# A change to a kernel

A Trainium2 kernel in raw Bass. Each change is traced through the code before it is run; then its result is given, and at the end why.

## The kernel

This version passes the check below. Parts that the changes do not touch are left out, as marked.

~~~python
from contextlib import ExitStack
import concourse.bass as bass
import numpy as np
from concourse import mybir
F32 = mybir.dt.float32
F16 = mybir.dt.float16
BF16 = mybir.dt.bfloat16
ALU = mybir.AluOpType
ACT = mybir.ActivationFunctionType
AX_X = mybir.AxisListType.X
P = 128
B, S, D = 32, 64, 128
HEADS, HD = 16, 8
HIDDEN = 512
EXPERTS, ED = 8, 512
CT = 512
# ... lines 17 to 20 left out
G = 4
VW = 2 * (HD + 1)
NB = P // S
STREAMS = range(2)
TS = TILES // 2
# ... lines 26 to 49 stand in the diff
    return SPLITS.index(name) + 1
class Core:
    pass
def build(nc, ins, out):
# ... lines 54 to 61 left out
def allocate(nc, ctx):
    k = Core()
    def sb(name, shape, dt=F32):
        return ctx.enter_context(nc.sbuf_tensor(name, shape, dt))
    def bank(name, width):
        return ctx.enter_context(nc.psum_tensor(name, [P, width], F32))
    def sem(name):
        return ctx.enter_context(nc.semaphore(name))
# ... lines 70 to 75 stand in the diff
    k.w1c = sb("w1c", [P, 3, 2, HIDDEN], F16)
# ... lines 77 to 83 stand in the diff
    k.causalb = sb("causalb", [P, S], BF16)
    k.blockb = sb("blockb", [P, P], BF16)
    k.b2 = sb("b2", [EXPERTS, P])
    k.sel = sb("sel", [S, EXPERTS, P], F16)
# ... lines 88 to 90 left out
    k.scal = sb("scal", [P, 8])
    k.qs = sb("qs", [P, G, CT], F16)
# ... lines 93 to 97 left out
    k.x0 = sb("x0", [P, TILES, D])
    k.xh = sb("xh", [P, 2, CT], F16)
    k.ch = sb("ch", [P, 2, CT], F16)
    k.qh = sb("qh", [P, 2, CT], F16)
    k.kh = sb("kh", [P, 2, CT], F16)
    k.kh1 = sb("kh1", [P, 2, CT], F16)
    k.oh = sb("oh", [P, 2, CT], F16)
    k.xqh = sb("xqh", [P, 3, 2, CT], F16)
# ... lines 106 to 108 left out
    k.pt = sb("pt", [P, 2, 2, 2, PAIRS * P // 2], F16)
# ... lines 110 to 116 left out
    k.x1 = sb("x1", [P, TILES, D])
    k.x2 = sb("x2", [P, TILES, D])
    k.x6 = sb("x6", [P, TILES, D])
    k.xr = sb("xr", [P, TILES, D])
    k.st = sb("st", [P, TILES, 6])
# ... lines 122 to 127 left out
    k.gl = sb("gl", [P, TILES, EXPERTS])
    k.ge = sb("ge", [P, TILES, EXPERTS])
    k.gm = sb("gm", [P, 4, TILES])
    k.g = sb("g", [P, TILES, EXPERTS])
# ... lines 132 to 138 stand in the diff
    k.pS, k.pT, k.pG, k.pZ, k.pY = bank("pS", 1024), bank("pT", 1024), bank("pG", 1024), bank("pZ", 512), bank("pY", 512)
    k.w_in = sem("w_in")
    k.w_made = sem("w_made")
    k.w_pool = sem("w_pool")
    k.w_act = sem("w_act")
# ... lines 144 to 146 left out
    k.base_a = sem("base_a")
# ... lines 148 to 151 left out
    k.h_hi = sem("h_hi")
    k.h_lo_v = sem("h_lo_v")
    k.h_lo_p = sem("h_lo_p")
# ... lines 155 to 160 left out
    k.m_ln_aggr = sem("m_ln_aggr")
    k.m_ln_pool = sem("m_ln_pool")
    k.m_ln_rstd = sem("m_ln_rstd")
# ... lines 164 to 173 stand in the diff
    k.stack_k2 = sems("stack_k2")
    k.bank_filled = sems("bank_filled")
    k.hi_done = sems("hi_done")
    k.lo_done = sems("lo_done")
    k.values_hi = sems("values_hi")
    k.values_lo = sems("values_lo")
    k.scores = sems("scores")
# ... lines 181 to 192 left out
    k.base_done = sems("base_done")
# ... lines 194 to 233 left out
def shared_buffers(nc, k):
# ... lines 235 to 237 left out
    k.x3 = k.x5 = k.x1
    k.x4 = k.x2
    k.ot = k.z
    k.xa, k.base, k.xq = k.xb, k.om, k.om
    k.th, k.hid, k.hq = ([t[:, s, i, :] for s in STREAMS] for t, i in ((k.sx, 0), (k.sx, 1), (k.pr, 0)))
    k.hqb = [k.pt[:, s, 0, 0, :].bitcast(BF16) for s in STREAMS]
# ... lines 244 to 252 stand in the diff
    def const(name):
        o, n = CONSTS[name]
        return k.consts[:, o:o + n]
# ... lines 256 to 261 left out
    def w(name):
        i = WEIGHTS.index(name)
        return k.wp[:, 0, i * P:(i + 1) * P], k.wp[:, 1, i * P:(i + 1) * P]
    k.const, k.row, k.col, k.w = const, row, col, w
def prologue(nc, k, ins):
    with ExitStack() as ctx:
# ... lines 268 to 274 stand in the diff
        t1, t2 = k.sx[:, 1, 0, :], k.sx[:, 1, 1, :]
        u1, u2, u3 = k.pr[:, 0, 0, :], k.pr[:, 0, 1, :], k.r[:, 1, :]
        cb = k.z[0:1].rearrange("p t d -> p (t d)")
        ws = k.am[:].rearrange("p a b -> p (a b)")
        seltmp = k.pr[0:S, 1, :, :].rearrange("p a b -> p (a b)")
        with nc.Block() as block:
            @block.sync
            def _(sp):
                sp.dma_start(st_w1, ins["w1c"]).then_inc(k.w_in, 16)
                sp.dma_start(st_w2, ins["w2c"]).then_inc(k.w_in, 16)
                sp.dma_start(k.rows[:], ins["rows"].partition_broadcast(P)).then_inc(k.w_in, 16)
                for j in range(3):
                    sp.dma_start(conv[j], ins["conv"][j * HIDDEN:(j + 1) * HIDDEN].partition_broadcast(P)
                                 ).then_inc(k.w_in, 16)
                sp.dma_start(cb, ins["convb"]).then_inc(k.w_in, 16)
                sp.dma_start(k.consts[:], ins["consts"]).then_inc(k.w_in, 16)
                sp.dma_start(k.cols[:], ins["cols"]).then_inc(k.w_in, 16)
# ... lines 292 to 304 stand in the diff
            @block.gpsimd
            def _(pool):
                pool.memset(k.onesf[:], 1.0).then_inc(k.w_pool, 1)
# ... lines 308 to 311 left out
                pool.memset(k.xqh[:], 0.0).then_inc(k.w_pool, 1)
# ... lines 313 to 315 left out
                for n, v in enumerate(k.vb):
                    pool.memset(v[0:S, :, :, HD:HD + 1], 1.0).then_inc(k.w_pool, 1)
                    pool.memset(v[S:P, :, :, VW - 1:VW], 1.0).then_inc(k.w_pool, 1)
            @block.vector
            def _(dve):
                done = [0]
                def step(ins_):
# ... lines 323 to 329 stand in the diff
                step(nc.vector.tensor_copy(k.causalb[:], k.const("causal")))
# ... lines 331 to 336 stand in the diff
                step(nc.vector.tensor_tensor(k.convb[32:33, :], cb, k.convb[0:1, :], ALU.subtract))
                step(nc.vector.tensor_reduce(ws[:, 0:1], st_w1, AX_X, ALU.add, apply_absolute_value=True))
                step(nc.vector.tensor_reduce(ws[:, 1:2], st_w2, AX_X, ALU.add, apply_absolute_value=True))
# ... lines 340 to 344 left out
                for i, (src, t) in enumerate(((st_w1, t1), (st_w2, t2))):
# ... lines 346 to 350 left out
                    else:
                        step(nc.vector.tensor_scalar(k.w2q[:].rearrange("p b m -> p (b m)"), t, 1.0, None, ALU.min))
                for j, u in enumerate((u1, u2, u3)):
# ... lines 354 to 360 stand in the diff
                    step(nc.vector.memset(t[:].rearrange("p g j t -> p (g j t)").bitcast(F32), 0.0))
# ... lines 362 to 368 stand in the diff
    scale_sha = float(D) ** -0.5
    pY = k.pY[:]
    def toks(ap, s):
        return ap[..., s * ST:(s + 1) * ST]
    def own(s):
        return slice(s * TS, (s + 1) * TS)
    def tiles(ap):
        return ap.rearrange("p (t m) -> p t m", m=P)
    def flat(ap):
        return ap.rearrange("p a b -> p (a b)")
    def bank_s(s):
        return k.pS[:, 512 * s:512 * s + 512]
    def bank_t(s):
# ... lines 382 to 404 stand in the diff
        return bank, dst[:, 0, s * ST:(s + 1) * ST], dst[:, 1, s * ST:(s + 1) * ST], bias
    def up_bank(u):
        return (k.pZ[:], bank_s(0), bank_s(1))[u % 3]
# ... lines 408 to 412 left out
    with nc.Block() as block:
        @block.sync
        def _(sp):
            for s in STREAMS:
                sp.dma_start(k.xT[s], ins["xT"][:, bass.ds(chunk * CT + s * ST, ST)]).then_inc(k.in_xT[s], 16)
                sp.dma_start(k.cT[s], ins["cT"][:, bass.ds(chunk * CT + s * ST, ST)]).then_inc(k.in_cT[s], 16)
            for s in STREAMS:
                src = at(xs_d, chunk)[:, SEQS * s:SEQS * s + SEQS]
# ... lines 421 to 437 stand in the diff
                for twin in range(2):
                    sp.dma_start(dst[twin], toks(hl[:], s)).then_inc(spread[s], 16)
                sp.wait_ge(spread[s], 32)
# ... lines 441 to 457 stand in the diff
        @block.tensor
        def _(pe):
            ident = k.const("ident")
            def mm(o, a, b, start, stop):
                return nc.tensor.matmul(o, a, b, start=start, stop=stop)
            def mm3(o, a, b, start=True, stop=True):
                mm(o, a[0], b[0], start, False)
                mm(o, a[0], b[1], False, False)
                return mm(o, a[1], b[0], False, stop)
            def hl(t, s, i=None):
                lo = s * ST + (i or 0) * P
                n = ST if i is None else P
# ... lines 470 to 475 stand in the diff
                last.then_inc(k.bank_filled[s], 1)
            def transpose_tiles(src, bank, s):
                for i in range(TS):
                    last = nc.tensor.transpose(tiles(bank)[:, i, :], src[:, i, :], ident)
                last.then_inc(k.bank_filled[s], 1)
            def values(n, bank, s):
                for b in range(SEQS):
                    tok = slice(s * ST + b * S, s * ST + (b + 1) * S)
                    for h in range(2):
                        wv = [w.rearrange("p (a h d) -> p h a d", a=PAIRS, h=2)[:, h] for w in k.w(f"v{n}")]
                        last = mm3(bank[S * h:S * h + S, b * S:(b + 1) * S], (k.ch[:, 0, tok], k.ch[:, 1, tok]), wv)
                last.then_inc(k.bank_filled[s], 1)
            def scores(m, s, i):
# ... lines 489 to 493 left out
                for b in range(NB):
                    lo = s * ST + t * P + b * S
                    for g in range(2):
                        last = nc.tensor.matmul(bank_s(s)[S * b:S * b + S, 256 * g:256 * g + 256],
# ... lines 498 to 500 left out
            def transpose_probs(m, s, i):
# ... lines 502 to 505 left out
                for p in range(PAIRS // 2):
                    last = nc.tensor.transpose(bank_t(s)[:, p * P:(p + 1) * P], k.pr[:, s, n % 2, p * P:(p + 1) * P],
                                               ident)
                last.then_inc(k.probs_T[s], 1)
            def attend(m, s, i):
# ... lines 511 to 514 left out
                for b in range(NB):
                    for p in range(PAIRS // 2):
# ... lines 517 to 521 left out
                        last = nc.tensor.matmul(o[:, 0:VW], k.pt[:, s, n % 2, 1, tok], v[:, 0:VW],
                                                start=False, stop=True, skip_group_check=True)
                last.then_inc(k.attended[s], 1)
            def multi_head(m, stack_k):
# ... lines 526 to 532 stand in the diff
                            scores(m, s, i)
                    for s in STREAMS:
                        if 1 <= i <= STEPS:
# ... lines 536 to 539 left out
            def single_head_scores(n, s):
                pe.wait_ge(k.lo_done[s], split(f"sk{n}"))
                bank = bank_s(s)[:, 0:ST]
                mm(bank, k.identb[:], k.blockb[:, None, :].to_broadcast([P, TS, P]), True, True)
                for i in range(TS):
                    q, key = hl(k.qh, s, i), hl(k.kh, s, i)
                    for a, b in ((0, 0), (0, 1), (1, 0)):
                        last = nc.tensor.matmul(tiles(bank)[:, i, :], q[a], key[b], start=False, stop=(a == 1),
                                                skip_group_check=True)
                last.then_inc(k.bank_filled[s], 1)
# ... lines 550 to 552 left out
            def single_head_attend(n, s):
                pe.wait_ge(k.lo_done[s], split(f"sp{n}"))
                for i in range(TS):
                    last = mm3(tiles(bank_g(s)[:, 0:ST])[:, i, :], hl(k.vh, s, i), hl(k.pth, s, i))
                last.then_inc(k.bank_filled[s], 1)
            def single_head_out(n, s, wo):
                pe.wait_ge(k.lo_done[s], split(f"so{n}"))
# ... lines 560 to 582 stand in the diff
            for s in STREAMS:
                pe.wait_ge(k.ln_done[s], TS)
# ... lines 585 to 593 stand in the diff
                transpose_tiles(k.om[:, own(s)], bank_g(s)[:, 0:ST], s)
            for s in STREAMS:
                pe.wait_ge(k.lo_done[s], split("o1"))
                project_tiles(k.w("o1"), k.oh, bank_t(s)[:, 0:ST], s)
# ... lines 598 to 600 left out
            def conv(s, i):
# ... lines 602 to 604 left out
                for tap in range(3):
                    wt = [k.w1c[:, tap, c, :] for c in (0, 1)]
                    last = mm3(bank_s(s), hl(k.xqh[:, tap], s, i), wt, start=False, stop=(tap == 2))
                last.then_inc(k.conv_done[s], 1)
            def down_ternary(s, i):
# ... lines 610 to 613 left out
                for b in range(HB):
                    last = nc.tensor.transpose(hb[:, b * P:(b + 1) * P], k.hqb[s][:, b * P:(b + 1) * P], k.identb[:])
# ... lines 616 to 619 left out
                for b in range(HB):
                    last = mm(bank_g(s)[:, i * P:(i + 1) * P], k.hqT[s][:, b, :], k.w2q[:, b, :], b == 0, b == HB - 1)
# ... lines 622 to 640 left out
                project_tiles(k.w("rv"), k.xh, bank_g(s)[:, 0:ST], s)
# ... lines 642 to 647 left out
            for s in STREAMS:
                single_head_out(0, s, "ro")
            for s in STREAMS:
                pe.wait_ge(k.ln_done[s], 4 * TS)
# ... lines 652 to 660 stand in the diff
                transpose_tiles(k.om[:, own(s)], bank_g(s)[:, 0:ST], s)
            for s in STREAMS:
                pe.wait_ge(k.lo_done[s], split("o2"))
                project_tiles(k.w("o2"), k.oh, bank_t(s)[:, 0:ST], s)
# ... lines 665 to 667 left out
            for s in STREAMS:
                pe.wait_ge(k.lo_done[s], split("x5"))
                project("fq", k.xh, bank_s(s)[:, 0:ST], s)
                project("fk", k.xh, bank_t(s)[:, 0:ST], s)
                project_tiles(k.w("fv"), k.xh, bank_g(s)[:, 0:ST], s)
# ... lines 673 to 683 left out
            for s in STREAMS:
                pe.wait_ge(k.lo_done[s], split("x6"))
                for i in range(TS):
                    last = mm3(bank_t(s)[:, i * EXPERTS:(i + 1) * EXPERTS], hl(k.x6h, s, i),
                               (k.wg[:, 0, :], k.wg[:, 1, :]))
                last.then_inc(k.bank_filled[s], 1)
            def up(e, j):
# ... lines 691 to 699 left out
                cols = slice((EB * e + j) * P, (EB * e + j + 1) * P)
                mm3(up_bank(u), (k.w1e[:, 0, cols], k.w1e[:, 1, cols]), (k.x6h[:, 0, :], k.x6h[:, 1, :])
                    ).then_inc(k.up_done, 1)
            def gates_T(s):
                pe.wait_ge(k.gate_v[s], 6)
                for i in range(TS):
                    last = nc.tensor.transpose(bank_g(s)[0:EXPERTS, i * P:(i + 1) * P], k.g[:, s * TS + i, :], ident)
                last.then_inc(k.bank_filled[s], 1)
            def down(e):
# ... lines 709 to 714 left out
                for j in range(EB):
                    cols = slice((EB * e + j) * P, (EB * e + j + 1) * P)
                    h = k.hh[:, e % 2, j, :, :]
                    last = mm3(pY, (k.w2e[:, 0, cols], k.w2e[:, 1, cols]), (h[:, 0, :], h[:, 1, :]),
# ... lines 719 to 734 left out
            for t in range(TILES):
                last = nc.tensor.transpose(tiles(pY)[:, t, :], k.acc[:, t * P:(t + 1) * P], ident)
            last.then_inc(k.y_T, 1)
        @block.scalar
        def _(act):
            def hi(name, s):
                bank, dst, _, bias = split_of(name, s)
                act.wait_ge(k.bank_filled[s], filled(name))
                if bias is None:
                    i = nc.scalar.copy(dst, bank)
                else:
                    i = nc.scalar.activation(dst, bank, ACT.Identity, bias=k.col(bias))
                i.then_inc(k.hi_done[s], 1)
# ... lines 748 to 753 stand in the diff
                    c = h * (HD + 1)
                    nc.scalar.copy(o[S * h:S * h + S, :, c:c + HD], src).then_inc(k.values_hi[s], 1)
            def probs_hi(m, s, i):
# ... lines 757 to 760 left out
                nc.scalar.copy(k.pt[:, s, n % 2, 0, :], bank_t(s)).then_inc(k.probs_hi[s], 1)
# ... lines 762 to 786 left out
            def single_head(n):
                for s in STREAMS:
                    act.wait_ge(k.s_shift[s], n + 1)
                    nc.scalar.activation(flat(k.sp[s]), flat(k.ssx[s]), ACT.Exp, scale=scale_sha).then_inc(k.s_exp[s], 1)
                hi_both(f"sp{n}")
                hi_both(f"so{n}")
            for s in STREAMS:
                act.wait_ge(k.in_xT[s], 16)
                nc.scalar.copy(k.xh[:, 0, s * ST:(s + 1) * ST], k.xT[s]).then_inc(k.hi_done[s], 1)
# ... lines 796 to 819 stand in the diff
            def hidden_int(s, i):
                act.wait_ge(k.h_magic[s], i + 1)
                if i:
                    act.wait_ge(k.h_T[s], i)
                nc.scalar.activation(k.hqb[s], k.hq[s], ACT.Identity, bias=k.scal[:, 2:3]).then_inc(k.h_int[s], 1)
            def tanh(s, i):
                act.wait_ge(k.conv_done[s], i + 1)
                nc.scalar.activation(k.th[s], bank_s(s), ACT.Tanh).then_inc(k.tanh_done[s], 1)
            def hidden_T(s, i):
# ... lines 829 to 831 left out
                nc.scalar.copy(flat(k.hqT[s]), bank_t(s)[:, 0:256].bitcast(BF16)).then_inc(k.h_copied[s], 1)
# ... lines 833 to 843 left out
            for s in STREAMS:
                act.wait_ge(k.rope_done[s], 1)
                nc.scalar.copy(k.qh[:, 0, s * ST:(s + 1) * ST], k.rc[s]).then_inc(k.hi_done[s], 1)
            for s in STREAMS:
                act.wait_ge(k.rope_done[s], 2)
                act.wait_ge(k.stack_k2[s], 64)
                nc.scalar.copy(k.kh[:, 0, s * ST:(s + 1) * ST], k.rc[s]).then_inc(k.hi_done[s], 1)
# ... lines 851 to 857 stand in the diff
            for s in STREAMS:
                hi("sq1", s)
                hi("sk1", s)
                act.wait_ge(k.v_biased[s], 1)
                nc.scalar.copy(k.vh[:, 0, s * ST:(s + 1) * ST], k.ra[s]).then_inc(k.hi_done[s], 1)
            single_head(1)
            hi_both("x6")
            for s in STREAMS:
                act.wait_ge(k.gate_v[s], 3)
                nc.scalar.activation(flat(k.ge[:, own(s)]), flat(k.gl[:, own(s)]), ACT.Exp).then_inc(k.gate_e[s], 1)
            def relu(e, j):
                u, n = (EB + 1) * e + j, EB * e + j
                act.wait_ge(k.up_done, u + 1)
                if j == EB:
                    if e > 1:
# ... lines 873 to 882 stand in the diff
                    if (e, j) == (0, EB):
                        for s in STREAMS:
                            src = bank_g(s)[0:EXPERTS, 0:ST]
                            act.wait_ge(k.bank_filled[s], filled("gt"))
                            nc.scalar.copy(k.gT[:, s * ST:(s + 1) * ST], src).then_inc(k.gT_f32[s], 1)
                            nc.scalar.copy(k.gTh[0:EXPERTS, s * ST:(s + 1) * ST], src).then_inc(k.gT_hi[s], 1)
                    relu(e, j)
        @block.vector
        def _(dve):
            V = nc.vector
            def lo(name, s):
                bank, h, l, bias = split_of(name, s)
                dve.wait_ge(k.hi_done[s], split(name))
# ... lines 896 to 899 left out
                i.then_inc(k.lo_done[s], 1)
            def lo_both(name):
                for s in STREAMS:
                    lo(name, s)
            def lo_of(t, src, name, s):
# ... lines 905 to 913 stand in the diff
                                    ALU.subtract).then_inc(k.values_lo[s], 1)
            def row_max(m, s, i):
                n = STEPS * m + i
                dve.wait_ge(k.scores[s], n + 1)
# ... lines 918 to 943 left out
            def out_norm(m, s, t):
# ... lines 945 to 948 left out
                dst = k.osum[:, s, :] if m == 0 else k.om[:, s * TS + t, :]
# ... lines 950 to 996 left out
            def single_head(n, dst, base):
# ... lines 998 to 1009 left out
                for s in STREAMS:
                    dve.wait_ge(k.s_max[s], 2 * n + 2)
                    V.reciprocal(k.sm[:, 2, own(s)], k.sm[:, 1, own(s)]).then_inc(k.s_recip[s], 1)
                lo_both(f"sp{n}")
                lo_both(f"so{n}")
                for s in STREAMS:
                    dve.wait_ge(k.bank_filled[s], filled(f"sy{n}"))
# ... lines 1017 to 1019 left out
                    for i in range(TS):
                        t = s * TS + i
                        V.scalar_tensor_tensor(dst[:, t, :], tiles(bank_t(s)[:, 0:ST])[:, i, :], k.sm[:, 2, t:t + 1],
                                               base[:, t, :], ALU.mult, ALU.add).then_inc(k.z_done[s], 1)
            for s in STREAMS:
# ... lines 1025 to 1049 stand in the diff
            layernorm(1, k.x2, lambda s: (k.z_done[s], 1))
            for s in STREAMS:
                dve.wait_ge(k.ln_done[s], 2 * TS)
# ... lines 1053 to 1058 left out
            for s in STREAMS:
                dve.wait_ge(k.q_scale[s], 1)
                V.reciprocal(k.am[:, 2, own(s)], k.am[:, 1, own(s)]).then_inc(k.q_scale[s], 1)
# ... lines 1062 to 1124 left out
            for n, name in enumerate(("rqs", "rks")):
                cos = k.const("cos")[:, None, :].to_broadcast([P, SEQS, S])
                sin = k.const("sin")[:, None, :].to_broadcast([P, SEQS, S])
                for s in STREAMS:
                    bank = (bank_s, bank_t)[n](s)
# ... lines 1130 to 1132 left out
                    V.tensor_tensor(by_seq(k.ra[s]), by_seq(bank[:, 0:ST]), cos, ALU.mult).then_inc(k.rope_a[s], 1)
                    V.tensor_tensor(by_seq(k.rb[s]), by_seq(bank[:, ST:2 * ST]), sin, ALU.mult).then_inc(k.rope_a[s], 1)
                for s in STREAMS:
                    dve.wait_ge(k.rope_a[s], 2 * n + 2)
                    if n:
                        dve.wait_ge(k.lo_done[s], split("sq0"))
                    V.tensor_tensor(k.rc[s], k.ra[s], k.rb[s], ALU.add).then_inc(k.rope_done[s], 1)
                for s in STREAMS:
                    dve.wait_ge(k.rope_done[s], n + 1)
                    lo_of((k.qh, k.kh)[n], k.rc[s], ("sq0", "sk0")[n], s)
            lo_both("sv0")
# ... lines 1144 to 1150 stand in the diff
            layernorm(4, k.x5, lambda s: (k.z_done[s], 2 + 2 * TS))
            lo_both("x5")
            for s in STREAMS:
                lo("sq1", s)
                lo("sk1", s)
                dve.wait_ge(k.bank_filled[s], filled("sv1"))
                V.tensor_tensor(tiles(k.ra[s]), tiles(bank_g(s)[:, 0:ST]),
                                k.row("fv")[:, None, :].to_broadcast([P, TS, D]), ALU.add).then_inc(k.v_biased[s], 1)
# ... lines 1159 to 1183 left out
            def weigh(e):
                dve.wait_ge(k.down_e, e + 1)
                dve.wait_ge(k.up_read, (EB + 1) * (e + 1))
                if e:
                    dve.wait_ge(k.acc_done, e)
                V.tensor_tensor(k.ym[:], pY, k.gB[:, e % 2, :], ALU.mult).then_inc(k.y_scaled, 1)
            for n in range(EXPERTS * EB):
                e, j = n // EB, n % EB
# ... lines 1192 to 1201 stand in the diff
                        src = bank_g(s)[0:EXPERTS, 0:ST]
                        dve.wait_ge(k.gT_hi[s], 1)
                        V.tensor_tensor(k.gTh[32:32 + EXPERTS, s * ST:(s + 1) * ST], src,
                                        k.gTh[0:EXPERTS, s * ST:(s + 1) * ST], ALU.subtract).then_inc(k.gT_lo[s], 1)
# ... lines 1206 to 1213 left out
            V.tensor_tensor(flat(k.ot[:]), pY, flat(k.xr[:]), ALU.add).then_inc(k.m_sum, 1)
# ... lines 1215 to 1225 left out
        def _(pool):
            Q = nc.gpsimd
# ... lines 1228 to 1249 left out
            for s in STREAMS:
                pool.wait_ge(k.z_done[s], 2 + 3 * TS)
                Q.tensor_tensor(k.xr[:, own(s)], k.x5[:, own(s)], k.x6[:, own(s)], ALU.add).then_inc(k.xr_done[s], 1)
            def add_up(e):
# ... lines 1254 to 1256 left out
                else:
                    pool.wait_ge(k.acc_init, 1)
                Q.tensor_tensor(k.acc[:], k.acc[:], k.ym[:], ALU.add).then_inc(k.acc_done, 1)
# ... lines 1260 to 1266 stand in the diff
            add_up(EXPERTS - 1)
            pool.wait_ge(k.m_ln_aggr, TILES)
            Q.tensor_scalar(k.ve[:], k.mv[:, :, 1], EPS, None, ALU.add).then_inc(k.m_ln_pool, 1)
            pool.wait_ge(k.m_ln_pool, 1)
            Q.tensor_tensor(k.rstd[:], k.ve[:], k.half[:], ALU.pow).then_inc(k.m_ln_rstd, 1)
def _constants():
# ... lines 1273 to 1280 left out
    inv = (1.0 / np.float32(10000.0) ** (np.arange(0, D, 2, dtype=np.float32) / np.float32(D))).astype(np.float32)
    ang = np.outer(np.arange(S, dtype=np.float32), inv).astype(np.float32)
    c[:, 448:512] = np.repeat(np.cos(ang).T, 2, axis=0)
# ... lines 1284 to 1289 stand in the diff
    return c, sel.reshape(S, EXPERTS * P)
def kernel(**inputs):
    from concourse import bacc
    from concourse.bass_utils import run_bass_kernel_spmd
    a = {n: np.asarray(v) for n, v in inputs.items()}
# ... lines 1295 to 1308 stand in the diff
        "x": a["x"].reshape(B * S, D),
# ... lines 1310 to 1315 stand in the diff
        "w1c": t(a["L0_ffn_w1"]),
# ... lines 1317 to 1322 stand in the diff
                                a["L0_attn_gamma"].reshape(1)]),
        "conv": t(a["L0_ffn_conv_w"].reshape(HIDDEN, 3)).reshape(-1),
        "b2": a["L1_ffn_b2"],
# ... lines 1326 to 1329 left out
    in_map, ins = {}, {}
    for name, v in arrays.items():
        v = np.ascontiguousarray(v)
        in_map[f"in_{name}"] = v
        ins[name] = nc.dram_tensor(f"in_{name}", v.shape, F32, kind="ExternalInput").ap()
# ... lines 1335 to 1338 left out
~~~

## The check

Each version is built for the chip and then run in the instruction-level simulator with its race detector on. The run must end, and the outputs must be finite and agree with the reference within bounds. A version can fail by a data race, a semaphore race, a deadlock, NaN or inf, wrong values, a read of memory that it has not written, or a refusal by the build. The simulator fills memory that was never written with NaN and refuses most reads of bytes that still belong to an earlier tile.

## Change 1, to the kernel above

~~~diff
--- before.py
+++ after.py
@@ -26,24 +26,27 @@
 ST = CT // 2
 SEQS = CB // 2
 STEPS = 2 * TS
+RB = 2
 EB = ED // P
 HB = HIDDEN // P
 MAGIC = 12582912.0
 NEG = -1.0e30
 EPS = 1e-5
-WEIGHTS = ["q0", "k0", "q1", "k1", "v1", "o1", "rq", "rk", "rqs", "rks", "rv", "ro",
-           "q2", "k2", "v2", "o2", "fq", "fk", "fv", "fo"]
-COLS = ["q1", "k1", "v1", "q2", "k2", "v2", "fq", "fk"]
+WEIGHTS = ["k0", "k1", "v1", "o1", "rq", "rk", "rqs", "rks", "rv", "ro",
+           "k2", "v2", "o2", "fq", "fk", "fv", "fo"]
+ATTENTIONS = 3
+COLS = ["k1", "v1", "k2", "v2", "fq", "fk"]
+QCOL, B1COL = len(COLS), len(COLS) + 2 * G
 ROWS = {"o1": (0, 128), "o2": (128, 128), "fo": (256, 128), "fv": (384, 128), "bg": (512, 8), "abg": (520, 3)}
 NROW = 523
 CONSTS = {"ident": (0, 128), "mean": (128, 128), "causal": (256, 64), "block": (320, 128),
-          "cos": (448, 64), "sin": (512, 64)}
-NCONST = 576
-FILLS = ["q0", "k0", "k1", "v1", "v2", "mc", "k2", "x1", "q1", "o1", "y1", "xq", "x3",
+          "cos": (448, 64), "sin": (512, 64), "is_lo": (576, 1)}
+NCONST = 577
+FILLS = ["k0", "k1", "v1", "v2", "mc", "q0", "k2", "x1", "q1", "o1", "y1", "xq", "x3",
          "rq", "rqs", "rk", "rks", "sv0", "ss0", "sp0", "so0", "sy0", "x4",
          "q2", "o2", "y2", "x5", "sq1", "sk1", "sv1", "ss1", "sp1", "so1", "sy1", "x6", "gl", "gt"]
-SPLITS = ["x", "c", "q0", "k0", "k1", "k2", "x1", "q1", "o1", "xq", "x3", "sq0", "sk0", "sv0", "sp0",
-          "so0", "x4", "q2", "o2", "x5", "sq1", "sk1", "sv1", "sp1", "so1", "x6"]
+SPLITS = ["x", "c", "k0", "k1", "k2", "x1", "o1", "xq", "x3", "sq0", "sk0", "sv0", "sp0",
+          "so0", "x4", "o2", "x5", "sq1", "sk1", "sv1", "sp1", "so1", "x6"]
 def filled(name):
     return FILLS.index(name) + 1
 def split(name):
@@ -70,6 +73,7 @@
     def sems(name):
         return [sem(f"{name}{s}") for s in STREAMS]
     k.wp = sb("wp", [P, 2, len(WEIGHTS) * P], F16)
+    k.wq = sb("wq", [P, 2, ATTENTIONS * G * P], F16)
     k.wg = sb("wg", [P, 2, EXPERTS], F16)
     k.w1e = sb("w1e", [P, 2, EXPERTS * ED], F16)
     k.w2e = sb("w2e", [P, 2, EXPERTS * EB * P], F16)
@@ -77,7 +81,8 @@
     k.w2q = sb("w2q", [P, HB, P], BF16)
     k.convb = sb("convb", [S, HIDDEN], F16)
     k.c2 = sb("c2", [P, 1])
-    k.cols = sb("cols", [P, len(COLS) + EXPERTS * EB])
+    k.cols = sb("cols", [P, B1COL + EXPERTS * EB])
+    k.qcol_lo = sb("qcol_lo", [P, 2 * G])
     k.rows = sb("rows", [P, NROW])
     k.consts = sb("consts", [P, NCONST])
     k.identb = sb("identb", [P, P], BF16)
@@ -132,7 +137,7 @@
     k.gT = sb("gT", [EXPERTS, CT])
     k.gTh = sb("gTh", [S, CT], F16)
     k.gB = sb("gB", [P, 2, CT])
-    k.r = sb("r", [P, 4, CT])
+    k.r = sb("r", [P, RB, CT])
     k.hh = sb("hh", [P, 2, EB, 2, CT], F16)
     k.ym = sb("ym", [P, CT])
     k.acc = sb("acc", [P, CT])
@@ -164,10 +169,10 @@
     k.in_xdup = sems("in_xdup")
     k.in_xT = sems("in_xT")
     k.in_cT = sems("in_cT")
-    k.spread_q = sems("spread_q")
     k.spread_k0 = sems("spread_k0")
     k.spread_k1 = sems("spread_k1")
     k.spread_k2 = sems("spread_k2")
+    k.q_masked = sems("q_masked")
     k.stack_q = sems("stack_q")
     k.stack_k0 = sems("stack_k0")
     k.stack_k1 = sems("stack_k1")
@@ -244,9 +249,9 @@
     k.hqT = [k.pt[:, s, 0, 1, :].bitcast(BF16).rearrange("p (b m) -> p b m", b=HB) for s in STREAMS]
     k.ra, k.rb, k.rc = ([t[:, s, 1, a:a + ST] for s in STREAMS] for t, a in ((k.pr, 0), (k.pr, ST), (k.sx, 0)))
     k.xT, k.cT = k.ra, k.rb
+    k.q_lo = [k.pt[:, s, 0].rearrange("p l (g t) -> p (l g) t", t=ST) for s in STREAMS]
     k.xdup = [k.sx[:, s, 0, :].rearrange("p (b d) -> p b d", d=D) for s in STREAMS]
     k.ssx, k.sp = ([t[:, s, 0, 0:ST].rearrange("p (t m) -> p t m", m=P) for s in STREAMS] for t in (k.sx, k.pr))
-    k.q_scratch = [nc.dram_tensor(f"q_scratch{s}", (4 * P, ST), F16, kind="Internal").ap() for s in STREAMS]
     k.k_scratch = [[nc.dram_tensor(f"k_scratch{n}{s}", (4 * P, ST), F16, kind="Internal").ap() for s in STREAMS]
                    for n in range(3)]
 def named_parts(k):
@@ -268,7 +273,8 @@
         st_w1e = k.ks0[:].rearrange("p g j t -> p (g j t)").bitcast(F32)
         st_w2e = k.ks1[:].rearrange("p g j t -> p (g j t)").bitcast(F32)
         st = k.hh[:].rearrange("p q b l t -> p (q b l t)").bitcast(F32)
-        st_wp, st_wg = st[:, 0:len(WEIGHTS) * P], st[:, 3072:3072 + EXPERTS]
+        nwp, nwq = len(WEIGHTS) * P, ATTENTIONS * G * P
+        st_wp, st_wq, st_wg = st[:, 0:nwp], st[:, nwp:nwp + nwq], st[:, nwp + nwq:nwp + nwq + EXPERTS]
         conv = [k.gB[:, 0, :], k.gB[:, 1, :], k.r[:, 0, :]]
         st_w1 = k.sx[:, 0, 0, :]
         st_w2 = k.sx[:, 0, 1, :]
@@ -292,13 +298,15 @@
                 sp.dma_start(k.b2[:], ins["b2"]).then_inc(k.w_in, 16)
                 sp.dma_start(seltmp, ins["sel"]).then_inc(k.w_in, 16)
                 sp.dma_start(st_wg, ins["wg"]).then_inc(k.w_in, 16)
+                sp.dma_start(st_wq, ins["wq"]).then_inc(k.w_in, 16)
                 sp.dma_start(st_wp, ins["wp"]).then_inc(k.w_in, 16)
                 sp.dma_start(st_w1e, ins["w1e"]).then_inc(k.w_in, 16)
                 sp.dma_start(st_w2e, ins["w2e"]).then_inc(k.w_in, 16)
             @block.scalar
             def _(act):
-                act.wait_ge(k.w_in, 16 * 15)
+                act.wait_ge(k.w_in, 16 * 16)
                 nc.scalar.copy(k.wp[:, 0, :], st_wp).then_inc(k.w_act, 1)
+                nc.scalar.copy(k.wq[:, 0, :], st_wq).then_inc(k.w_act, 1)
                 nc.scalar.copy(k.wg[:, 0, :], st_wg).then_inc(k.w_act, 1)
                 nc.scalar.copy(k.w1e[:, 0, :], st_w1e).then_inc(k.w_act, 1)
                 nc.scalar.copy(k.w2e[:, 0, :], st_w2e).then_inc(k.w_act, 1)
@@ -323,7 +331,7 @@
                     ins_.then_inc(k.w_made, 1)
                     done[0] += 1
                     dve.wait_ge(k.w_made, done[0])
-                dve.wait_ge(k.w_in, 16 * 15)
+                dve.wait_ge(k.w_in, 16 * 16)
                 step(nc.vector.tensor_scalar(k.scal[:, 0:1], k.row("abg")[:, 0:1], 1.0, None, ALU.add))
                 step(nc.vector.tensor_scalar(k.scal[:, 1:2], k.row("abg")[:, 2:3], -1.0, None, ALU.mult))
                 step(nc.vector.tensor_copy(k.identb[:], k.const("ident")))
@@ -331,6 +339,8 @@
                 step(nc.vector.tensor_copy(k.blockb[:], k.const("block")))
                 step(nc.vector.memset(k.scal[:, 2:3], -MAGIC))
                 step(nc.vector.tensor_copy(k.sel[:].rearrange("p e m -> p (e m)"), seltmp))
+                for g in range(2 * G):
+                    step(nc.vector.tensor_tensor(k.qcol_lo[:, g:g + 1], k.cols[:, QCOL + g:QCOL + g + 1], k.const("is_lo"), ALU.mult))
                 dve.wait_ge(k.w_pool, 15)
                 step(nc.vector.tensor_scalar(cb, cb, 0.5, None, ALU.mult))
                 step(nc.vector.tensor_copy(k.convb[0:1, :], cb))
@@ -354,7 +364,7 @@
                     step(nc.vector.tensor_tensor(u, t1, conv[j], ALU.mult))
                     step(nc.vector.tensor_copy(k.w1c[:, j, 0, :], u))
                     step(nc.vector.tensor_tensor(k.w1c[:, j, 1, :], u, k.w1c[:, j, 0, :], ALU.subtract))
-                for n, (full, hl) in enumerate(((st_wp, k.wp), (st_wg, k.wg), (st_w1e, k.w1e), (st_w2e, k.w2e))):
+                for n, (full, hl) in enumerate(((st_wp, k.wp), (st_wq, k.wq), (st_wg, k.wg), (st_w1e, k.w1e), (st_w2e, k.w2e))):
                     dve.wait_ge(k.w_act, n + 1)
                     step(nc.vector.tensor_tensor(hl[:, 1, :], full, hl[:, 0, :], ALU.subtract))
                 for t in k.ks[0:2]:
@@ -362,7 +372,7 @@
             @block.tensor
             def _(pe):
                 pe.wait_ge(k.w_pool, 2)
-                pe.wait_ge(k.w_made, 12)
+                pe.wait_ge(k.w_made, 12 + 2 * G)
                 nc.tensor.matmul(k.pG[:, 0:2], k.onesf[:], ws[:, 0:2], start=True, stop=True).then_inc(k.w_pe, 1)
 def chunk_block(nc, k, ins, out, chunk):
     scale_mha = float(HD) ** -0.5
@@ -382,23 +392,25 @@
         return k.pT[:, 512 * s:512 * s + 512]
     def bank_g(s):
         return k.pG[:, 512 * s:512 * s + 512]
+    def stacked_bank(s, g):
+        return (bank_s(s), bank_t(s))[g // 2][:, g % 2 * ST:g % 2 * ST + ST]
     def attended_view(s):
         return bank_g(s)[:, 0:PAIRS * 2 * VW].rearrange("p (a l h d) -> p a l h d", a=PAIRS, l=2, h=2)
     def values_of(m, s):
         if m == 0:
             return [k.xdup[s][S * h:S * h + S].rearrange("p b (a h d) -> p (b a) h d", a=PAIRS, h=2)[:, :, h]
                     for h in range(2)]
-        bank = (bank_s(s), bank_t(s))[m - 1]
-        return [bank[S * h:S * h + S, 0:ST].rearrange("p (c d) -> p c d", d=HD) for h in range(2)]
+        bank = bank_g(s)[:, (m - 1) * ST:m * ST]
+        return [bank[S * h:S * h + S].rearrange("p (c d) -> p c d", d=HD) for h in range(2)]
     def values_buffer(m, s):
         return k.vb[m][:, SEQS * s:SEQS * s + SEQS].rearrange("p b a w -> p (b a) w")
     def split_of(name, s):
         S_, T_, G_ = bank_s(s)[:, 0:ST], bank_t(s)[:, 0:ST], bank_g(s)[:, 0:ST]
         bank, dst, bias = {
-            "q0": (S_, k.qh, None), "k0": (T_, k.kh, None), "k1": (G_, k.kh1, "k1"), "k2": (T_, k.kh, "k2"),
-            "x1": (G_, k.xh, None), "q1": (S_, k.qh, "q1"), "o1": (G_, k.oh, "v1"), "xq": (G_, k.xqh[:, 1], None),
+            "k0": (S_, k.kh, None), "k1": (T_, k.kh1, "k1"), "k2": (T_, k.kh, "k2"),
+            "x1": (G_, k.xh, None), "o1": (G_, k.oh, "v1"), "xq": (G_, k.xqh[:, 1], None),
             "x3": (G_, k.xh, None), "sv0": (G_, k.vh, None), "sp0": (T_, k.pth, None), "so0": (G_, k.oh, None),
-            "x4": (G_, k.xh, None), "q2": (S_, k.qh, "q2"), "o2": (G_, k.oh, "v2"), "x5": (G_, k.xh, None),
+            "x4": (G_, k.xh, None), "o2": (G_, k.oh, "v2"), "x5": (G_, k.xh, None),
             "sq1": (S_, k.qh, "fq"), "sk1": (T_, k.kh, "fk"), "sp1": (T_, k.pth, None), "so1": (G_, k.oh, None),
             "x6": (G_, k.x6h, None),
         }[name]
@@ -421,17 +433,6 @@
                 sp.dma_start(k.xdup[s][0:S], src).then_inc(k.in_xdup[s], 16)
                 sp.dma_start(k.xdup[s][S:P], src).then_inc(k.in_xdup[s], 16)
             sp.dma_start(k.x0[:], at(x0_d, chunk)).then_inc(k.in_x, 16)
-            def stack_queries(n, s):
-                sp.wait_ge(k.lo_done[s], split(f"q{n}"))
-                dst = k.q_scratch[s].rearrange("(d a b) t -> a d b t", a=2, b=2)
-                for part in range(2):
-                    src = toks(k.qh[:, part], s)[:, None, :].to_broadcast([P, 2, ST])
-                    sp.dma_start(dst[part], src).then_inc(k.spread_q[s], 16)
-                if n:
-                    sp.wait_ge(k.scores[s], STEPS * n)
-                sp.wait_ge(k.spread_q[s], 32 * (n + 1))
-                sp.dma_start(toks(k.qs[:], s), k.q_scratch[s].rearrange("(g p) t -> p g t", g=G)
-                             ).then_inc(k.stack_q[s], 16)
             def stack_keys(n, s, hl, spread, stacked):
                 sp.wait_ge(k.lo_done[s], split(f"k{n}"))
                 dst = k.k_scratch[n][s].rearrange("(d a b) t -> a d b t", a=2, b=2)
@@ -441,17 +442,10 @@
                 src = k.k_scratch[n][s].rearrange("(g j p) t -> j p g t", g=G, j=4)
                 for j in range(4):
                     sp.dma_start(toks(k.ks[n][32 * j:32 * j + 32, :, j, :], s), src[j]).then_inc(stacked[s], 16)
-            for s in STREAMS:
-                stack_queries(0, s)
-                stack_keys(0, s, k.kh, k.spread_k0, k.stack_k0)
-            for s in STREAMS:
-                stack_keys(1, s, k.kh1, k.spread_k1, k.stack_k1)
-            for s in STREAMS:
-                stack_queries(1, s)
-            for s in STREAMS:
-                stack_keys(2, s, k.kh, k.spread_k2, k.stack_k2)
-            for s in STREAMS:
-                stack_queries(2, s)
+            for n, hl, spread, stacked in ((0, k.kh, k.spread_k0, k.stack_k0), (1, k.kh1, k.spread_k1, k.stack_k1),
+                                           (2, k.kh, k.spread_k2, k.stack_k2)):
+                for s in STREAMS:
+                    stack_keys(n, s, hl, spread, stacked)
             sp.wait_ge(k.m_ln_done, TILES)
             sp.dma_start(at(out_d, chunk), k.ot[:]).then_inc(k.out_done, 16)
             sp.wait_ge(k.out_done, 16)
@@ -470,6 +464,11 @@
                 return t[:, 0, lo:lo + n], t[:, 1, lo:lo + n]
             def project(w, src, bank, s):
                 mm3(bank, k.w(w), hl(src, s)).then_inc(k.bank_filled[s], 1)
+            def project_queries(m, s):
+                for g in range(G):
+                    cols = slice((G * m + g) * P, (G * m + g + 1) * P)
+                    last = mm3(stacked_bank(s, g), (k.wq[:, 0, cols], k.wq[:, 1, cols]), hl(k.xh, s))
+                last.then_inc(k.bank_filled[s], 1)
             def project_tiles(w, src, bank, s):
                 for i in range(TS):
                     last = mm3(tiles(bank)[:, i, :], hl(src, s, i), w)
@@ -526,7 +525,7 @@
                 for i in range(STEPS + 2):
                     for s in STREAMS:
                         if i == 0:
-                            pe.wait_ge(k.stack_q[s], 16 * (m + 1))
+                            pe.wait_ge(k.stack_q[s], G * (m + 1))
                             pe.wait_ge(stack_k[s], 64)
                             pe.wait_ge(k.values_lo[s], 2 * (m + 1))
                         if i < STEPS:
@@ -560,23 +559,22 @@
                 project_tiles(k.w(wo), k.oh, bank_t(s)[:, 0:ST], s)
             for s in STREAMS:
                 pe.wait_ge(k.lo_done[s], split("x"))
-                project("q0", k.xh, bank_s(s)[:, 0:ST], s)
-                project("k0", k.xh, bank_t(s)[:, 0:ST], s)
+                project("k0", k.xh, bank_s(s)[:, 0:ST], s)
                 pe.wait_ge(k.lo_done[s], split("c"))
-                project("k1", k.ch, bank_g(s)[:, 0:ST], s)
-            for s in STREAMS:
-                pe.wait_ge(k.lo_done[s], split("q0"))
-                values(1, bank_s(s), s)
+                project("k1", k.ch, bank_t(s)[:, 0:ST], s)
+            for s in STREAMS:
+                for m in (1, 2):
+                    values(m, bank_g(s)[:, (m - 1) * ST:m * ST], s)
+            for s in STREAMS:
                 pe.wait_ge(k.lo_done[s], split("k0"))
-                values(2, bank_t(s), s)
-                pe.wait_ge(k.lo_done[s], split("k1"))
                 pe.wait_ge(k.in_x, 16)
                 for i in range(TS):
-                    last = mm(tiles(bank_g(s)[:, 0:ST])[:, i, :], k.const("mean"), k.x0[:, s * TS + i, :], True, True)
+                    last = mm(tiles(bank_s(s)[:, 0:ST])[:, i, :], k.const("mean"), k.x0[:, s * TS + i, :], True, True)
                 last.then_inc(k.bank_filled[s], 1)
             for s in STREAMS:
-                pe.wait_ge(k.values_lo[s], 6)
+                pe.wait_ge(k.lo_done[s], split("k1"))
                 pe.wait_ge(k.base_done[s], 1)
+                project_queries(0, s)
             multi_head(0, k.stack_k0)
             for s in STREAMS:
                 project("k2", k.ch, bank_t(s)[:, 0:ST], s)
@@ -585,9 +583,7 @@
                 transpose_tiles(k.x1[:, own(s)], bank_g(s)[:, 0:ST], s)
             for s in STREAMS:
                 pe.wait_ge(k.lo_done[s], split("x1"))
-                project("q1", k.xh, bank_s(s)[:, 0:ST], s)
-            for s in STREAMS:
-                pe.wait_ge(k.lo_done[s], split("q1"))
+                project_queries(1, s)
             multi_head(1, k.stack_k1)
             for s in STREAMS:
                 pe.wait_ge(k.attn_out[s], TS * 2)
@@ -652,9 +648,7 @@
                 transpose_tiles(k.x4[:, own(s)], bank_g(s)[:, 0:ST], s)
             for s in STREAMS:
                 pe.wait_ge(k.lo_done[s], split("x4"))
-                project("q2", k.xh, bank_s(s)[:, 0:ST], s)
-            for s in STREAMS:
-                pe.wait_ge(k.lo_done[s], split("q2"))
+                project_queries(2, s)
             multi_head(2, k.stack_k2)
             for s in STREAMS:
                 pe.wait_ge(k.attn_out[s], TS * 3)
@@ -748,6 +742,13 @@
             def hi_both(name):
                 for s in STREAMS:
                     hi(name, s)
+            def mask_queries(m, s):
+                act.wait_ge(k.bank_filled[s], filled(f"q{m}"))
+                for g in range(G):
+                    c = G * (m - 1) + g
+                    bias = 0.0 if m == 0 else k.qcol_lo[:, c:c + 1]
+                    nc.scalar.activation(k.q_lo[s][:, g, :], stacked_bank(s, g), ACT.Identity, scale=k.const("is_lo"),
+                                         bias=bias).then_inc(k.q_masked[s], 1)
             def values_hi(m, s):
                 o = values_buffer(m, s)
                 for h, src in enumerate(values_of(m, s)):
@@ -796,24 +797,24 @@
                 act.wait_ge(k.in_cT[s], 16)
                 nc.scalar.copy(k.ch[:, 0, s * ST:(s + 1) * ST], k.cT[s]).then_inc(k.hi_done[s], 1)
             for s in STREAMS:
-                for n in ("q0", "k0", "k1"):
+                for n in ("k0", "k1"):
                     hi(n, s)
             for s in STREAMS:
                 act.wait_ge(k.in_xdup[s], 32)
                 values_hi(0, s)
             for s in STREAMS:
-                act.wait_ge(k.bank_filled[s], filled("v1"))
+                act.wait_ge(k.bank_filled[s], filled("v2"))
                 values_hi(1, s)
-                act.wait_ge(k.bank_filled[s], filled("v2"))
                 values_hi(2, s)
+            for s in STREAMS:
+                mask_queries(0, s)
             multi_head(0)
             for s in STREAMS:
                 act.wait_ge(k.stack_k0[s], 64)
                 hi("k2", s)
             hi_both("x1")
             for s in STREAMS:
-                act.wait_ge(k.stack_q[s], 16)
-                hi("q1", s)
+                mask_queries(1, s)
             multi_head(1)
             hi_both("o1")
             hi_both("xq")
@@ -851,7 +852,8 @@
                 hi("sv0", s)
             single_head(0)
             hi_both("x4")
-            hi_both("q2")
+            for s in STREAMS:
+                mask_queries(2, s)
             multi_head(2)
             hi_both("o2")
             hi_both("x5")
@@ -873,10 +875,10 @@
                         act.wait_ge(k.y_scaled, e - 1)
                     nc.scalar.copy(k.gB[:, e % 2, :], up_bank(u)).then_inc(k.up_read, 1)
                     return
-                if n > 3:
-                    act.wait_ge((k.h_lo_v, k.h_lo_p)[n % 2], (n - 4) // 2 + 1)
-                c = len(COLS) + n
-                nc.scalar.activation(k.r[:, n % 4, :], up_bank(u), ACT.Relu, bias=k.cols[:, c:c + 1]
+                if n >= RB:
+                    act.wait_ge((k.h_lo_v, k.h_lo_p)[n % 2], (n - RB) // 2 + 1)
+                c = B1COL + n
+                nc.scalar.activation(k.r[:, n % RB, :], up_bank(u), ACT.Relu, bias=k.cols[:, c:c + 1]
                                      ).then_inc(k.up_read, 1)
             for e in range(EXPERTS):
                 for j in range(EB + 1):
@@ -905,9 +907,20 @@
                 dve.wait_ge(k.hi_done[s], split(name))
                 V.tensor_tensor(t[:, 1, s * ST:(s + 1) * ST], src, t[:, 0, s * ST:(s + 1) * ST], ALU.subtract
                                 ).then_inc(k.lo_done[s], 1)
+            def stack_queries(m, s):
+                for g in range(G):
+                    if g % 2 == 0:
+                        dve.wait_ge(k.q_masked[s], G * m + g + 2)
+                    dst, bank, hi = toks(k.qs[:, g], s), stacked_bank(s, g), k.q_lo[s][:, g, :]
+                    if m == 0:
+                        i = V.tensor_tensor(dst, bank, hi, ALU.subtract)
+                    else:
+                        c = QCOL + G * (m - 1) + g
+                        i = V.scalar_tensor_tensor(dst, bank, k.cols[:, c:c + 1], hi, ALU.add, ALU.subtract)
+                    i.then_inc(k.stack_q[s], 1)
             def values_lo(m, s):
                 o = values_buffer(m, s)
-                dve.wait_ge(k.values_hi[s], 2 * (m + 1))
+                dve.wait_ge(k.values_hi[s], 2 if m == 0 else 6)
                 for h, src in enumerate(values_of(m, s)):
                     c, rows = h * (HD + 1), slice(S * h, S * h + S)
                     V.tensor_tensor(o[rows, :, VW + c:VW + c + HD], src, o[rows, :, c:c + HD],
@@ -1025,25 +1038,28 @@
                 lo_of(k.xh, k.xT[s], "x", s)
                 lo_of(k.ch, k.cT[s], "c", s)
             for s in STREAMS:
-                for n in ("q0", "k0", "k1"):
+                for n in ("k0", "k1"):
                     lo(n, s)
             for s in STREAMS:
                 values_lo(0, s)
+            for s in STREAMS:
+                dve.wait_ge(k.bank_filled[s], filled("mc"))
+                dve.wait_ge(k.base_a, 1)
+                V.scalar_tensor_tensor(flat(k.base[:, own(s)]), bank_s(s)[:, 0:ST], k.scal[:, 1:2],
+                                       flat(k.xa[:, own(s)]), ALU.mult, ALU.add).then_inc(k.base_done[s], 1)
             for s in STREAMS:
                 values_lo(1, s)
                 values_lo(2, s)
             for s in STREAMS:
-                dve.wait_ge(k.bank_filled[s], filled("mc"))
-                dve.wait_ge(k.base_a, 1)
-                V.scalar_tensor_tensor(flat(k.base[:, own(s)]), bank_g(s)[:, 0:ST], k.scal[:, 1:2],
-                                       flat(k.xa[:, own(s)]), ALU.mult, ALU.add).then_inc(k.base_done[s], 1)
+                stack_queries(0, s)
             for s in STREAMS:
                 dve.wait_ge(k.base_done[s], 1)
             multi_head(0)
             lo_both("k2")
             layernorm(0, k.x1, lambda s: (k.attn_out[s], TS))
             lo_both("x1")
-            lo_both("q1")
+            for s in STREAMS:
+                stack_queries(1, s)
             multi_head(1)
             lo_both("o1")
             residual(1, "y1")
@@ -1144,7 +1160,8 @@
             single_head(0, k.z, k.x3)
             layernorm(3, k.x4, lambda s: (k.z_done[s], 1 + 2 * TS))
             lo_both("x4")
-            lo_both("q2")
+            for s in STREAMS:
+                stack_queries(2, s)
             multi_head(2)
             lo_both("o2")
             residual(2, "y2")
@@ -1192,10 +1209,10 @@
                 dve.wait_ge(k.up_read, (EB + 1) * e + j + 1)
                 if e > 1:
                     dve.wait_ge(k.down_e, e - 1)
-                V.tensor_copy(k.hh[:, e % 2, j, 0, :], k.r[:, n % 4, :]).then_inc(k.h_hi, 1)
+                V.tensor_copy(k.hh[:, e % 2, j, 0, :], k.r[:, n % RB, :]).then_inc(k.h_hi, 1)
                 if n % 2 == 0:
                     dve.wait_ge(k.h_hi, n + 1)
-                    V.tensor_tensor(k.hh[:, e % 2, j, 1, :], k.r[:, n % 4, :], k.hh[:, e % 2, j, 0, :], ALU.subtract
+                    V.tensor_tensor(k.hh[:, e % 2, j, 1, :], k.r[:, n % RB, :], k.hh[:, e % 2, j, 0, :], ALU.subtract
                                     ).then_inc(k.h_lo_v, 1)
                 if n == EB - 1:
                     for s in STREAMS:
@@ -1260,7 +1277,7 @@
             for n in range(1, EXPERTS * EB, 2):
                 e, j = n // EB, n % EB
                 pool.wait_ge(k.h_hi, n + 1)
-                Q.tensor_tensor(k.hh[:, e % 2, j, 1, :], k.r[:, n % 4, :], k.hh[:, e % 2, j, 0, :], ALU.subtract
+                Q.tensor_tensor(k.hh[:, e % 2, j, 1, :], k.r[:, n % RB, :], k.hh[:, e % 2, j, 0, :], ALU.subtract
                                 ).then_inc(k.h_lo_p, 1)
                 if e and j == 3:
                     add_up(e - 1)
@@ -1284,6 +1301,7 @@
     sin = np.repeat(np.sin(ang).T, 2, axis=0)
     sin[0::2] *= -1
     c[:, 512:576] = sin
+    c[:, 576] = q % 4 >= 2
     sel = np.zeros((S, EXPERTS, P), np.float32)
     for e in range(EXPERTS):
         sel[e, e] = sel[32 + e, e] = 1.0
@@ -1295,14 +1313,16 @@
     t = np.transpose
     swap = np.arange(D) ^ 1
     rq, rk = t(a["L1_attn_wq"]), t(a["L1_attn_wk"])
+    feature = (np.arange(G * P) // (4 * HD) * HD + np.arange(G * P) // 4 % HD)
+    queries = {0: t(a["L0_attn_W_attn"][:D]), 1: t(a["L0_xattn_Wq"]), 2: a["L1_xattn_w_q"]}
     blocks = {
-        "q0": t(a["L0_attn_W_attn"][:D]), "k0": t(a["L0_attn_W_attn"][D:]),
-        "q1": t(a["L0_xattn_Wq"]), "k1": t(a["L0_xattn_Wk"]), "v1": t(a["L0_xattn_Wv"]), "o1": t(a["L0_xattn_Wo"]),
+        "k0": t(a["L0_attn_W_attn"][D:]),
+        "k1": t(a["L0_xattn_Wk"]), "v1": t(a["L0_xattn_Wv"]), "o1": t(a["L0_xattn_Wo"]),
         "rq": rq, "rk": rk, "rqs": rq[:, swap], "rks": rk[:, swap], "rv": t(a["L1_attn_wv"]), "ro": t(a["L1_attn_wo"]),
-        "q2": a["L1_xattn_w_q"], "k2": a["L1_xattn_w_k"], "v2": a["L1_xattn_w_v"], "o2": a["L1_xattn_w_o"],
+        "k2": a["L1_xattn_w_k"], "v2": a["L1_xattn_w_v"], "o2": a["L1_xattn_w_o"],
         "fq": a["L1_ffn_Wq"], "fk": a["L1_ffn_Wk"], "fv": a["L1_ffn_Wv"], "fo": a["L1_ffn_Wo"],
     }
-    columns = {"q1": "L0_xattn_bq", "k1": "L0_xattn_bk", "v1": "L0_xattn_bv", "q2": "L1_xattn_b_q",
+    columns = {"k1": "L0_xattn_bk", "v1": "L0_xattn_bv",
                "k2": "L1_xattn_b_k", "v2": "L1_xattn_b_v", "fq": "L1_ffn_bq", "fk": "L1_ffn_bk"}
     consts, sel = _constants()
     arrays = {
@@ -1310,6 +1330,7 @@
         "xT": t(a["x"].reshape(B * S, D)),
         "cT": t(a["ctx_1024"].reshape(B * S, D)),
         "wp": np.concatenate([blocks[n] for n in WEIGHTS], axis=1),
+        "wq": np.concatenate([queries[m][:, feature] for m in range(ATTENTIONS)], axis=1),
         "wg": a["L1_ffn_Wg"],
         "w1e": t(a["L1_ffn_W1"], (1, 0, 2)).reshape(D, EXPERTS * ED),
         "w2e": t(a["L1_ffn_W2"].reshape(EXPERTS, EB, P, D), (2, 0, 1, 3)).reshape(P, EXPERTS * EB * D),
@@ -1317,6 +1338,7 @@
         "w2c": t(a["L0_ffn_w2"].reshape(D, HB, P), (2, 1, 0)).reshape(P, HB * D),
         "convb": a["L0_ffn_conv_b"].reshape(1, HIDDEN),
         "cols": np.concatenate([a[columns[n]].reshape(D, 1) for n in COLS]
+                               + [t(a[n][feature].reshape(G, P)) for n in ("L0_xattn_bq", "L1_xattn_b_q")]
                                + [t(a["L1_ffn_b1"].reshape(EXPERTS * EB, P))], axis=1),
         "rows": np.concatenate([a["L0_xattn_bo"], a["L1_xattn_b_o"], a["L1_ffn_bo"], a["L1_ffn_bv"], a["L1_ffn_bg"],
                                 a["L0_attn_alpha"].reshape(1), a["L0_attn_beta"].reshape(1),
~~~

### Trace

1. The hunks, in order.
   - Constants: RB=2; WEIGHTS loses q0, q1, q2; COLS loses q1, q2; QCOL=6, B1COL=14; NCONST 577 with "is_lo"; FILLS reordered; SPLITS loses q0, q1, q2.
   - Buffers: `wq` [P,2,1536] F16, `cols` wider, `qcol_lo`, `r` cut from 4 slots to 2; `spread_q` becomes `q_masked`; `q_lo` aliases `pt[:, s, 0]`; `q_scratch` is removed.
   - Prologue: `st_wq`, one more DMA, 16 loads, eight more DVE steps for `qcol_lo`, PE wait 12+2G.
   - Chunk: `stacked_bank`, values in pG, k0 in pS, k1 in pT, mean in pS; `project_queries`, `mask_queries`, `stack_queries`.
   - Expert loop modulo RB; host arrays.

2. Staging space. `hh` holds 2·4·2·512 = 8192 F16, so 4096 F32. nwp = 17·128 = 2176, nwq = 1536, sum 3712, plus 8 = 3720, which fits. SBUF growth: wq 6144 B, `cols` +6·4 = 24 B (old 8+32=40 columns, new 14+32=46), `qcol_lo` 32 B, consts 4 B; wp shrinks by 3·128·2·2 = 1536 B and r by 4096 B. Net is about +572 B per partition. The total cannot be formed because allocations are left out.

3. Does the smaller `r` break prologue users? `conv[2] = k.r[:, 0, :]` and `u3 = k.r[:, 1, :]` are in range. A left-out line could use r[:,2]; it is not printed.

4. Prologue counts. Printed DMAs: w1c, w2c, rows, conv×3, convb, consts, cols = 9; b2, sel, wg, wq, wp, w1e, w2e = 7; total 16, matching `16 * 16`. ACT order wp, wq, wg, w1e, w2e matches the DVE enumeration with `w_act` n+1. PE's wait on `w_made`: before, scal×2, identb, causalb, blockb, memset, sel = 7; convb scaling, copy, subtract = 10; two reduces = 12. The eight new steps make 20 = 12+2G. The matmul reads ws after the reduces, so this closes.

5. `qcol_lo`: cols[:, 6+g] times `const("is_lo")`, a [P,1] operand, with g 0..7. Host cols: six COLS, then two [P,4] arrays, then b1. QCOL 6..13 are the biases, B1COL 14. `mask_queries` uses c=G(m-1)+g: 0..7. `t(a[n][feature].reshape(G,P))` gives [P,G]. This agrees.

6. The row layout of the stack. The old scratch used `(d a b) t`, row 4d+2a+b, a = hi/lo part for queries. So row r holds feature r//4 and lo when r%4>=2: is_lo = q%4>=2, and q is presumably the partition index, whose definition is left out. But 4·128 = 512 rows gives feature r//4 with r = g·128+p. The new `feature` is arange//32·8 + arange//4%8 = arange//4 (32a'+4b' gives 8a'+b'). It equals the old order. For queries `dst[part]` broadcast over b, so a is the part: hi rows r%4 in {0,1}, lo in {2,3}.

7. What does `stack_queries` write? mask: q_lo = F16(is_lo·q + is_lo·bias). On hi rows 0, on lo rows hi16(q+b). Then qs = (q+b) − q_lo: on hi rows q+b rounded to F16 = hi; on lo rows q+b−hi = lo. Correct. With bias 0.0 for m=0, it is an activation with a float bias and an AP scale, and 0.0 is the default form.

8. Banks of `stacked_bank`. g=0,1 in pS halves of 256, g=2,3 in pT. Each g writes [P,256], start=True. Two groups in one bank are sequential: g=0 completes before g=1 begins, so g=1's clear of bits does no harm to data, as the Trainium skill's PSUM page says only bits are cleared. project_queries(0): waits `lo_done` split("k1") and `base_done`. pT of s is last read by lo k1; pS by base from the mean. Both ordered. Matmul increments `bank_filled` once.

9. FILLS count at the start per stream: k0, k1, then v1, v2, mc, q0: PE order k0, k1, values(1), values(2), mean, project_queries. Same. Then k2, x1, q1: matches. q2 follows x4 as printed. SPLITS: x, c, k0, k1, k2, x1, o1...: ACT hi and DVE lo orders match: "k2", "x1", "o1", "xq". q removed on both sides. Closed.

10. values(1), (2) into pG: does anything precede? PE issues values with no wait after k0/k1; the first chunk has pG written by the prologue matmul before its Block end. pG halves 0:256 and 256:512 sit in one bank; each mm3 closes its group. values(2) writes the pG bank while ACT may read values(1)? ACT waits `filled("v2")` = 4, so both are done. DVE `values_lo` waits 6 for m=1,2, so ACT's reads are complete before DVE reads pG. PE's next pG write is `attend`, formerly covered by `values_lo[s] >= 6`, which was removed from the pre-multi_head waits.

11. That removal: `multi_head` waits `values_lo[s] >= 2*(m+1)`, 2 at m=0. But it also waits `stack_q[s] >= G`; DVE issues stack_queries(0) after values_lo(1), (2). The DVE queue is strict FIFO. However values_lo order `2,4,6` on one engine: does a race detector accept stack_q as implying values_lo? In-order completion on an engine is stated for PE matmuls, FIFO for DVE. The existing code leans on such order: `values_lo[s]` counting to 2 covers m=0 with successive increments, and lo_done stands for the earlier lo. Same-engine completion in order is needed for the partial counts of `values_lo[s]` and `lo_done[s]` here. The stack_q wait thus comes after all values_lo reads.

12. mask and stack PSUM sharing. ACT masks g=0,1 in pS, then g=2,3 in pT. DVE waits q_masked G·m+g+2: at g=0, 2, so ACT has left pS; at g=2, 4. No overlap on a bank. Then PE scores writes pS and transposes into pT after stack_q = 4. Good.

13. WAR on `q_lo` = pt[:, s, 0], 2·512 F16 = 4·256 rows: shape [P,4,256] if PAIRS·P/2 = 512 (PAIRS 8). probs_hi of i=0 (n even) writes pt[:, s, 0, 0]: it follows transpose, after scores, after stack_q. For m=1, mask writes pt slot 0, previously read by attend of m=0; q1 is filled after x1 through attn_out, so attends are done. For m=2, hqb/hqT alias pt slot 0: read by down matmuls long before x4.

14. `qs` WAR: stack_queries(1) writes qs, read by scores of m=0; q_masked follows bank_filled q1 on PE, later than scores. project_queries(1) pS/pT: pT was read by lo k2, and split("x1") comes after k2 in lo_done order. pS: last read by row_max/shift of m=0, before. At m=2 pS/pT: z_done reads by DVE precede x4 through layernorm. pS was last ss0, earlier.

15. `hi("k2")` needs kh free: waits stack_k0 64; kept. pT for k2 written after multi_head m=0: pT's probs readers are before attend. `hi("sq1")` and qh: sq0 follows with q0 writers removed, so fewer hazards. Old waits on `stack_q` 16 are gone with their writers.

16. Does lo k0 / mean order hold? mean writes pS after split("k0"). Base DVE waits mc=5; DVE issues base before values_lo(1,2), which wait for ACT; ACT waits v2=4. No cycle: mean depends only on k0 and in_x. xdup aliases sx slot 0; shift output after values_lo(0) by stack_q order. `xa, base` alias unaffected. xT/cT alias pr slot 1, unaffected.

17. Expert ring: relu n≥2 waits h_lo of parity n%2 ≥ (n-2)//2+1; n=2: h_lo_v≥1 (n=0); n=3: h_lo_p≥1 (n=1); n=31: h_lo_p≥15, n=29. The slot's hi copy precedes its lo. Pool add_up at j==3 waits weigh(e-1)'s y_scaled; weigh(e-1) waits up_read 5e and down(e-1). Could the tighter ring deadlock? relu n needs pool lo n-2. For n=4e+5, pool must finish n=4e+3, whose add_up(e-1) comes after its lo, then lo of 4e+5 gates relu 4e+7. add_up(e-1) needs weigh(e-1), needing down(e-1), needing its lo's: earlier. DVE's position of weigh is left out, but weigh(e-1) needs up_read 5e, i.e. all of expert e-1 only. DVE must not place it after h of expert e+1's j=3; Pool blocked at add_up(e-1) would hold lo 4e+5, relu 4e+7, hence DVE's copy n=4e+7. weigh(e-1) normally falls within expert e. relu's gB copy waits y_scaled e-1 for e>1, so weigh(e-2) only. PE `up` lookahead is left out, though three up banks remain drained by relu in order.

18. Forecast: the printed counts, banks and layouts agree. The riskiest access is PE's attend into pG after the dropped `values_lo >= 6` wait, closed by `stack_q` increments that follow on the same DVE queue. Residual risk is a detector that refuses the same-engine implication, SBUF space, and the shorter ring. A pass is expected.

Verdict before the run: it passes the check (chance of passing: 73 in 100).

### Result

The version passed the check.

## Why change 1 passed

A near version failed with a data race:

~~~text
PsumBankConflict: PSUM bank conflict (core 0): DVE READ(pS) and the earlier Activation READ(pS) both use PSUM bank 0, partitions 0-31, and nothing orders them: the earlier instruction is Activation instruction #11 and engine DVE is only synchronized with Activation instructions through #10.
Prior Instruction I-1845 : ACT Activation wait:S[bank_filled0]>=2 out=[dt.float16@kh1_set:[[1024, 128], [1, 256]]] in=[dt.float32@pS_set+256:[[1024, 128], [1, 256]], dt.float32@cols_set:[[46, 128], [1, 1]], 1, 0] func=ActivationFunctionType.Identity  update:S[hi_done0]++1
[cut]
~~~

From that version to this one (the hunks that bear on the fault; 5 others are left out):

~~~diff
--- before.py
+++ after.py
@@ -408,5 +408,5 @@
         S_, T_, G_ = bank_s(s)[:, 0:ST], bank_t(s)[:, 0:ST], bank_g(s)[:, 0:ST]
         bank, dst, bias = {
-            "k0": (S_, k.kh, None), "k1": (bank_s(s)[:, ST:2 * ST], k.kh1, "k1"), "k2": (T_, k.kh, "k2"),
+            "k0": (S_, k.kh, None), "k1": (T_, k.kh1, "k1"), "k2": (T_, k.kh, "k2"),
             "x1": (G_, k.xh, None), "o1": (G_, k.oh, "v1"), "xq": (G_, k.xqh[:, 1], None),
             "x3": (G_, k.xh, None), "sv0": (G_, k.vh, None), "sp0": (T_, k.pth, None), "so0": (G_, k.oh, None),
@@ -562,12 +562,14 @@
                 project("k0", k.xh, bank_s(s)[:, 0:ST], s)
                 pe.wait_ge(k.lo_done[s], split("c"))
-                project("k1", k.ch, bank_s(s)[:, ST:2 * ST], s)
-            for s in STREAMS:
+                project("k1", k.ch, bank_t(s)[:, 0:ST], s)
+            for s in STREAMS:
+                for m in (1, 2):
+                    values(m, bank_g(s)[:, (m - 1) * ST:m * ST], s)
+            for s in STREAMS:
+                pe.wait_ge(k.lo_done[s], split("k0"))
                 pe.wait_ge(k.in_x, 16)
                 for i in range(TS):
-                    last = mm(tiles(bank_t(s)[:, 0:ST])[:, i, :], k.const("mean"), k.x0[:, s * TS + i, :], True, True)
+                    last = mm(tiles(bank_s(s)[:, 0:ST])[:, i, :], k.const("mean"), k.x0[:, s * TS + i, :], True, True)
                 last.then_inc(k.bank_filled[s], 1)
-                for m in (1, 2):
-                    values(m, bank_g(s)[:, (m - 1) * ST:m * ST], s)
             for s in STREAMS:
                 pe.wait_ge(k.lo_done[s], split("k1"))
~~~

The risk is two engines reading one PSUM bank at once. Per stream, `hi` on Activation and `lo` on DVE read the same fill, and ACT goes on to the next fill while DVE subtracts the last. So, with no wait that orders these two reads, "k0" and "k1" need different banks. `"k0": (S_, k.kh, None), "k1": (T_, k.kh1, "k1")` puts them in pS and pT, and `project("k1", k.ch, bank_t(s)[:, 0:ST], s)` fills the same place. While DVE subtracts "k0" in pS, ACT copies "k1" from pT.

In the near version "k1" sat at `bank_s(s)[:, ST:2 * ST]`, the other half of the same bank. The message names Activation reading `pS_set+256` into `kh1_set`; the DVE side is not named, likely `lo` of "k0". That `lo` waits only for `split("k0")`, so DVE is synchronized through Activation instruction #10, and the "k1" copy is #11.

The mean now goes to pS after `pe.wait_ge(k.lo_done[s], split("k0"))`. For queries that share a bank in pairs, `dve.wait_ge(k.q_masked[s], G * m + g + 2)` under `if g % 2 == 0` keeps ACT out first.

The rule, that two engines' reads of one bank and quadrant need an order even at different columns, comes from the message; the Trainium skill's PSUM page agrees.

On a chip. No chip run of this version is shown, and a pass in the simulator leaves that open.

The trace in hindsight. The forecast was right. Step 12 tested the pairwise bank rule for the queries, and step 10 for the values. No step tested ACT's copy of "k1" against DVE's subtraction of "k0", the pair that failed in the near version; separate banks close it.

Step 16 is false in "mean depends only on k0 and in_x": on the in-order PE queue it also stands behind `values(1)` and `values(2)` and both streams' waits for `split("c")`. There is still no cycle. Step 10 is also false in that the write of `attend` into pG was "formerly covered by `values_lo[s] >= 6`": before the change the values stood in pS and pT, which that wait guarded, and pG held the mean, whose read `base_done` covered. The change itself put the values into pG.

Steps 3, 6 and 17 rested on left-out lines: other uses of `r`, the definition of `q`, the place of `weigh`. The pass settles for the checker the doubts over space, the ring of two and the dropped `values_lo` wait.

To carry over. When a change regroups PSUM fills that one engine copies and another then subtracts, list for each bank which reads of the two engines can overlap; two halves of one bank need an order between those reads, as when the second engine waits until the first has finished with both.
